# A change to a kernel

A Trainium2 kernel in raw Bass. Each change is traced through the code before it is run; then its result is given, and at the end why.

## The inputs

The reference program's inputs, by name, type and shape:

~~~text
x: float32 [8, 512, 2048]
ctx_4096: float32 [8, 512, 2048]
g_xattn: float32 [1]
g_ffn: float32 [1]
L0_ffn_W_base: float32 [2048, 2048]
L0_ffn_b_base: float32 [2048]
L0_ffn_W_gate: float32 [8, 2048]
L0_ffn_W_thr: float32 [2048]
L0_ffn_b_thr: float32 [1]
L0_ffn_A_w: float32 [8, 16, 2048]
L0_ffn_B_w: float32 [8, 2048, 16]
~~~

## The kernel

This version passes the check below. Parts that the changes do not touch are left out, as marked.

~~~python
import concourse.bass as bass
from concourse import mybir
from contextlib import ExitStack
import numpy as np
B, L, D = 8, 512, 2048
C = 512
HALF = L // 2
TT = L // 128
NCH = D // C
STEPS = B * NCH
CT = C // 128
TOPK = int(2 * np.log(L))
EPS = 1e-5
ROWS = B * L // 128
E, R = 8, 16
KD = D // 128
NG = E * R + E + 1
# ... lines 18 to 20 left out
ER, EI, EIZ, ERZM, ERZP, OR, OI = range(7)
FWD = 7 * 2 * 128
INV = 4 * HALF
TABLE = FWD + INV + 128
# ... lines 25 to 39 left out
def newton(dve, step, done, sqrt_done, sqrt_n, var, std, tmp, mean, scale, bias, factor):
    ALU = mybir.AluOpType
    dve.wait_ge(sqrt_done, sqrt_n)
    dve.reciprocal(scale[:, :], std[:, :]).then_inc(step, 1)
    dve.wait_ge(step, done + 1)
    dve.tensor_tensor(tmp[:, :], scale[:, :], scale[:, :], ALU.mult).then_inc(step, 1)
    dve.wait_ge(step, done + 2)
    dve.tensor_tensor(tmp[:, :], tmp[:, :], var[:, :], ALU.mult).then_inc(step, 1)
    dve.wait_ge(step, done + 3)
    dve.tensor_scalar(tmp[:, :], tmp[:, :], -0.5 * factor, 1.5 * factor, ALU.mult, ALU.add).then_inc(step, 1)
    dve.wait_ge(step, done + 4)
    dve.tensor_tensor(scale[:, :], scale[:, :], tmp[:, :], ALU.mult).then_inc(step, 1)
    dve.wait_ge(step, done + 5)
    dve.scalar_tensor_tensor(out=bias[:, :], in0=mean, scalar=-1.0, in1=scale[:, :],
                             op0=ALU.mult, op1=ALU.mult).then_inc(step, 1)
def flamingo_kernel(nc, x, ctx_v, g_xattn, g_ffn, w_base, b_base, w_gate, w_thr, b_thr, a_w, b_w,
                    tables, out):
    f32, f16 = mybir.dt.float32, mybir.dt.float16
    ALU, ACT, AX = mybir.AluOpType, mybir.ActivationFunctionType, mybir.AxisListType
    ds = bass.ds
    x2 = nc.dram_tensor("x2_scratch", (B, L, D), f32, kind="Internal").ap()
    x_t = x.rearrange("b (k p) c -> b p k c", p=128)
    v_t = ctx_v.rearrange("b (k p) c -> b p k c", p=128)
    x2_t = x2.rearrange("b (k p) c -> b p k c", p=128)
    x_rows = x.rearrange("b (k p) c -> (b k) p c", p=128)
    x2_rows = x2.rearrange("b (k p) c -> (b k) p c", p=128)
    out_rows = out.rearrange("b (k p) c -> (b k) p c", p=128)
    whole = ExitStack()
    with whole:
        def sem(name):
            return whole.enter_context(nc.semaphore(name))
# ... lines 71 to 123 stand in the diff
            table = sb("table", [128, FWD + INV])
            fwd = table[:, 0:FWD].rearrange("p (a j g) -> p a j g", a=7, j=2)
            inv = table[:, FWD:FWD + INV].rearrange("p (a q) -> p a q", a=4)
            xt = sb("xt", [128, 2, TT, C])
            qf = sb("qf", [128, TT, C])
            vt = sb("vt", [128, 2, TT, C])
# ... lines 130 to 134 left out
            prod_b = sb("prod_b", [128, 4, C])
            halves = sb("halves", [128, CT, C])
            corr = sb("corr", [128, CT, C])
            top = sb("top", [128, CT, 16])
            neg_max, w_sum, w_inv = sb("neg_max", [128, CT]), sb("w_sum", [128, CT]), sb("w_inv", [128, CT])
            w_time = sb("w_time", [128, TT, C])
# ... lines 141 to 155 stand in the diff
            corr_ready, top_ready, exp_made, w_made, w_scaled = (sem("corr_ready"), sem("top_ready"), sem("exp_made"),
                                                                 sem("w_made"), sem("w_scaled"))
            w_turned, w_copied, wspec_made, wspec_copied = (sem("w_turned"), sem("w_copied"), sem("wspec_made"),
                                                            sem("wspec_copied"))
            term_made, term_added, dc_added, out_made, out_used = (sem("term_made"), sem("term_added"), sem("dc_added"),
# ... lines 161 to 179 stand in the diff
            Q_TABLES = [ER, EIZ, ERZM, OR, OI]
            @block.sync
            def _(sp):
                def load_v(i, par):
                    if least(i) >= 2:
                        sp.wait_ge(v_made, 8 * (i - 1))
                    b, c = i // NCH, (i % NCH) * C
                    sp.nop(nofuse=True)
                    sp.dma_start(vt[:, par, :, :], v_t[b, :, :, ds(c, C)]).then_inc(v_loaded[par], 16)
                    sp.dma_start(v_last[:, par, :], ctx_v[b, L - 1:L, ds(c, C)].to_broadcast([128, C]))\
                      .then_inc(v_loaded[par], 16)
                def load_x(i, par):
                    if least(i) >= 2:
                        sp.wait_ge(q_folded, 4 * (i - 1))
# ... lines 194 to 228 stand in the diff
                    for n in range(8):
                        if n < 4:
                            if least(i) >= 1:
# ... lines 232 to 239 left out
                        for j in range(2):
                            rhs = vt[:, par, 2 + j, :] if n < 4 else kf[:, j + (2 if tab >= OR else 0), :]
                            mm = pe.matmul(back[n % 4][:, :], fwd[:, tab, j, :], rhs, start=(j == 0), stop=(j == 1))
                        mm.then_inc(v_made, 1)
                def q_spectra(i):
                    for n in range(5):
# ... lines 246 to 256 left out
                        for j in range(2):
                            mm = pe.matmul(front[n % 3][:, :], fwd[:, tab, j, :], qf[:, j + (2 if tab >= OR else 0), :],
                                           start=(j == 0), stop=(j == 1))
                        mm.then_inc(q_made, 1)
                def turn_w(c):
                    for j in range(TT):
# ... lines 263 to 266 left out
                        for ct in range(CT):
                            if j == 0:
                                pe.wait_ge(w_scaled, 4 * c + ct + 1)
                            mm = pe.transpose(back[j][:, ct * 128:(ct + 1) * 128], corr[:, ct, j * 128:(j + 1) * 128],
                                              ident[:, :])
                        mm.then_inc(w_turned, 1)
                def w_spectra(c):
                    for k in range(10):
# ... lines 275 to 283 left out
                        for j in range(2):
                            mm = pe.matmul(front[(5 + k) % 3][:, :], fwd[:, tab, j, :], w_time[:, 2 * y + j, :],
                                           start=(j == 0), stop=(j == 1))
                        mm.then_inc(wspec_made, 1)
                def correlate(i):
                    pe.wait_ge(prod_made, 2 * (i + 1))
                    for ct in range(CT):
# ... lines 291 to 294 left out
                        for o in range(2):
                            for k in range(2):
                                slot = o + 2 * k
                                mm = pe.matmul(back[ct][:, o * HALF:(o + 1) * HALF],
                                               prod_a[:, slot, ct * 128:(ct + 1) * 128], inv[:, slot, :],
                                               start=(k == 0), stop=(k == 1))
                        mm.then_inc(corr_made, 1)
                def out_tiles(c):
                    for j in range(TT):
# ... lines 304 to 309 left out
                        if j == 0:
                            pe.wait_ge(dc_added, 3 * c + 2)
                        if j == 2:
                            pe.wait_ge(dc_added, 3 * c + 3)
                        h, p = OUT_ORDER[j] // 2, OUT_ORDER[j] % 2
                        for slot in range(4):
                            mm = pe.matmul(back[j][:, :], inv[:, slot, p * 128:(p + 1) * 128], spec_o[:, h, slot, :],
                                           start=(slot == 0), stop=(slot == 3))
                        mm.then_inc(out_made, 1)
# ... lines 319 to 325 stand in the diff
                        turn_w(i - 1)
                        w_spectra(i - 1)
                    if most(i) < STEPS:
                        correlate(i)
                    if most(i) + 1 < STEPS:
                        v_spectra(i + 1, 1 - par)
                    if least(i) >= 1:
                        out_tiles(i - 1)
                steps(pe, step)
            @block.scalar
# ... lines 336 to 345 stand in the diff
                    for n in range(8):
                        act.wait_ge(v_made, 8 * i + n + 1)
                        to = (spec_v1 if n < 4 else spec_v)[:, par, n % 4, :]
                        act.activation(to, back[n % 4][:, :], ACT.Copy).then_inc(v_copied, 1)
                def copy_w(c):
                    if least(c) >= 1:
                        act.wait_ge(wspec_made, 10 * c)
                    for j in range(TT):
                        act.wait_ge(w_turned, 4 * c + j + 1)
                        act.activation(w_time[:, j, :], back[j][:, :], ACT.Copy).then_inc(w_copied, 1)
# ... lines 356 to 362 left out
                def copy_halves(i):
                    if least(i) >= 1:
                        act.wait_ge(w_made, 4 * i)
                    for ct in range(CT):
                        act.wait_ge(corr_made, 4 * i + ct + 1)
                        act.activation(halves[:, ct, :], back[ct][:, :], ACT.Copy).then_inc(halves_copied, 1)
                def weigh(i):
                    act.wait_ge(top_ready, 1 + 4 * i)
                    for ct in range(CT):
                        act.activation(halves[:, ct, :], corr[:, ct, :], ACT.Exp, bias=neg_max[:, ct:ct + 1])\
                           .then_inc(exp_made, 1)
                    act.wait_ge(top_ready, 4 * (i + 1))
# ... lines 375 to 386 stand in the diff
                        normalise(i + 1, 1 - par)
                        copy_v(i + 1, 1 - par)
                    if most(i) < STEPS:
                        weigh(i)
                steps(act, step)
            @block.vector
            def _(dve):
# ... lines 394 to 428 left out
                def top_k(i):
# ... lines 430 to 432 left out
                    for ct in range(CT):
                        e, o = halves[:, ct, 0:HALF], halves[:, ct, HALF:C]
                        dve.wait_ge(halves_copied, 4 * i + ct + 1)
                        dve.tensor_tensor(corr[:, ct, 0:HALF], e, o, ALU.add).then_inc(corr_ready, 1)
                        dve.tensor_tensor(corr[:, ct, HALF:C], e, o, ALU.subtract).then_inc(corr_ready, 1)
                    base = 20 * i
                    for ct in range(CT):
                        dve.wait_ge(corr_ready, base + 2 * ct + 2)
                        dve.nop(nofuse=True)
                        dve.max(top[:, ct, 0:8], corr[:, ct, :]).then_inc(corr_ready, 1)
                    dve.wait_ge(corr_ready, base + 12)
                    dve.tensor_scalar(neg_max[:, :], top[:, :, 0], -1.0, None, ALU.mult).then_inc(top_ready, 1)
# ... lines 445 to 447 left out
                    for ct in range(CT):
                        dve.wait_ge(corr_ready, base + 12 + ct + 1)
                        dve.nop(nofuse=True)
                        dve.max(top[:, ct, 8:16], prod_b[:, ct, :]).then_inc(corr_ready, 1)
                    for ct in range(CT):
                        dve.wait_ge(corr_ready, base + 16 + ct + 1)
                        dve.wait_ge(exp_made, 4 * i + ct + 1)
                        dve.scalar_tensor_tensor(out=corr[:, ct, :], in0=corr[:, ct, :], scalar=top[:, ct, TOPK - 1:TOPK],
                                                 in1=halves[:, ct, :], op0=ALU.is_ge, op1=ALU.mult,
# ... lines 457 to 484 stand in the diff
                def prepare_v(i, par):
                    pool.wait_ge(v_loaded[par], 32 * (i // 2 + 1))
                    if least(i) >= 1:
# ... lines 488 to 492 left out
                    for j in range(4):
                        pool.tensor_tensor(kf[:, j, :], vt[:, par, j % 2, :], vt[:, par, 2 + j % 2, :],
                                           ALU.add if j < 2 else ALU.subtract).then_inc(k_folded, 1)
                def fold_q(i, par):
                    if least(i) >= 1:
                        pool.wait_ge(q_made, 5 * i)
                    pool.wait_ge(x_normed, 4 * (i + 1))
                    for j in range(4):
                        pool.tensor_tensor(qf[:, j, :], xt[:, par, j % 2, :], xt[:, par, 2 + j % 2, :],
                                           ALU.add if j < 2 else ALU.subtract).then_inc(q_folded, 1)
                def sum_qk(i):
                    pool.wait_ge(q_used, 5 * (i + 1))
                    pool.tensor_tensor(prod_a[:, 0:2, :], prod_a[:, 0:2, :], prod_b[:, 0:2, :], ALU.add)\
# ... lines 506 to 518 stand in the diff
                        pool.wait_ge(term_made, 12 * c + made)
                        if own:
                            pool.wait_ge(term_added, 8 * c + own)
                        pool.tensor_tensor(to, to, term[:, t % 3], sign).then_inc(term_added, 1)
                        if t in (1, 7):
                            if t == 1:
# ... lines 525 to 542 stand in the diff
        with ExitStack() as s:
            def sb(name, shape, dt=f32):
                return s.enter_context(nc.sbuf_tensor(name, shape, dt))
            w_hi, w_lo = sb("w_hi", [128, KD, D], f16), sb("w_lo", [128, KD, D], f16)
            ag_hi, ag_lo = sb("ag_hi", [128, KD, NG], f16), sb("ag_lo", [128, KD, NG], f16)
# ... lines 548 to 554 stand in the diff
            var, std, tmp = sb("var2", [128, ROWS]), sb("std2", [128, ROWS]), sb("tmp2", [128, ROWS])
            thr_b, out_gate = sb("thr_b", [128, 1]), sb("out_gate", [128, 1])
            logit = sb("logit", [128, NG])
            lmax, esum, erec, wsum, wzero = (sb(n, [128, 1]) for n in ("lmax", "esum", "erec", "wsum", "wzero"))
            thr = sb("thr", [128, 1])
            gate = sb("gate", [128, E])
            hw = sb("hw", [128, E * R])
            hwt_hi, hwt_lo = sb("hwt_hi", [128, 128], f16), sb("hwt_lo", [128, 128], f16)
            row_loaded = [sem("wrow_loaded0"), sem("wrow_loaded1")]
            small_loaded, b_loaded = sem("small_loaded"), sem("b_loaded")
            wt_made, wt_hi, wt_lo = sem("wt_made"), sem("wt_hi"), sem("wt_lo")
            ln2_step, ln2_sqrt, bias_ready = sem("ln2_step"), sem("ln2_sqrt"), sem("bias_ready")
# ... lines 567 to 579 left out
            with nc.Block() as block:
                @block.sync
                def _(sp):
                    sp.dma_start(bias[:, :], b_base.rearrange("(a n) -> a n", a=1).to_broadcast([128, D])).then_inc(small_loaded, 16)
                    sp.dma_start(thr_b[:, :], b_thr.to_broadcast([128, 1])).then_inc(small_loaded, 16)
                    b_view = norm[:, :].rearrange("p (n e r) -> p n e r", e=E, r=R)
                    for e in range(E):
                        sp.dma_start(b_view[:, :, e, :], b_w[e].rearrange("(n p) r -> p n r", p=128)).then_inc(b_loaded, 16)
                    for n in range(JOBS):
                        if n >= 2:
                            sp.wait_ge(wt_made, 4 * (n - 1))
                        if n < NW:
                            sp.dma_start(row[:, n % 2, :], w_base[n * 128:(n + 1) * 128, :]).then_inc(row_loaded[n % 2], 16)
                        elif n == NW:
                            sp.dma_start(row[:, n % 2, :], a_w.rearrange("e r d -> (e r) d")).then_inc(row_loaded[n % 2], 16)
                        else:
                            sp.dma_start(row[0:E, n % 2, :], w_gate).then_inc(row_loaded[n % 2], 16)
                            sp.dma_start(row[E:E + 1, n % 2, :], w_thr.rearrange("(a n) -> a n", a=1)).then_inc(row_loaded[n % 2], 16)
                @block.tensor
                def _(pe):
                    for n in range(JOBS):
                        pe.wait_ge(row_loaded[n % 2], 16 * (n // 2 + 1) + (16 if n == JOBS - 1 else 0))
                        rows = 128 if n <= NW else E + 1
                        for q in range(4):
# ... lines 604 to 607 left out
                            for k in range(4):
                                d = (4 * q + k) * 128
                                mm = pe.transpose(view[:, k, :], row[0:rows, n % 2, d:d + 128], ident[0:rows, 0:rows])
                            mm.then_inc(wt_made, 1)
                    pe.wait_ge(b_loaded, 16 * E)
                    for q in range(4):
# ... lines 614 to 616 left out
                        for k in range(4):
                            mm = pe.transpose(bank[g % 8][:, k * 128:(k + 1) * 128], norm[:, (4 * q + k) * 128:(4 * q + k + 1) * 128],
# ... lines 619 to 621 left out
                def _(act):
                    for g in range(4 * JOBS + 4):
                        act.wait_ge(wt_made, g + 1)
                        if g < 4 * JOBS:
                            to, view = weight_target(g // 4, g % 4, 0), weight_bank(g // 4, g % 4)
                        else:
                            q = g - 4 * JOBS
                            to, view = b_hi[:, q * 512:(q + 1) * 512], bank[g % 8][:, :]
                        act.activation(to, view, ACT.Copy, scale=W_SCALE).then_inc(wt_hi, 1)
                    act.wait_ge(ln2_step, 1)
                    act.activation(std[:, :], var[:, :], ACT.Sqrt).then_inc(ln2_sqrt, 1)
                @block.vector
                def _(dve):
# ... lines 635 to 648 left out
                    dve.tensor_scalar(var[:, :], mv[:, :, 1], EPS, None, ALU.add).then_inc(ln2_step, 1)
                    newton(dve, ln2_step, 1, ln2_sqrt, 1, var, std, tmp, mv[:, :, 0], ln2_scale, ln2_bias, N_SCALE)
                    dve.wait_ge(small_loaded, 32)
                    dve.tensor_scalar(bias[:, :], bias[:, :], gates[:, 1:2], None, ALU.mult).then_inc(bias_ready, 1)
                    dve.tensor_scalar(out_gate[:, :], gates[:, 1:2], DESCALE, None, ALU.mult).then_inc(bias_ready, 1)
                    dve.tensor_scalar(thr_b[:, :], thr_b[:, :], -1.0, None, ALU.mult).then_inc(bias_ready, 1)
            x2_loaded = [sem("x2_loaded0"), sem("x2_loaded1")]
            out_stored = [sem("out_stored0"), sem("out_stored1")]
            normed, turned, nt_hi_made, nt_lo_made = sem("normed"), sem("turned"), sem("nt_hi_made"), sem("nt_lo_made")
# ... lines 658 to 663 stand in the diff
            FLOOP = (2, ROWS - 2)
            def fleast(i):
                return i if isinstance(i, int) else FLOOP[0]
            def fmost(i):
                return i if isinstance(i, int) else FLOOP[1] - 1
# ... lines 669 to 676 left out
            with nc.Block() as block:
                @block.sync
                def _(sp):
                    def load(i, par):
                        if fleast(i) >= 2:
                            sp.wait_ge(out_stored[par], 16 * (i // 2))
                        sp.nop(nofuse=True)
                        sp.dma_start(row[:, par, :], x2_rows[i]).then_inc(x2_loaded[par], 16)
                    def step(i, par):
                        if fmost(i) + 1 < ROWS:
                            load(i + 1, 1 - par)
                        sp.wait_ge(out_ready, 4 * (i + 1))
                        sp.nop(nofuse=True)
                        sp.dma_start(out_rows[i], row[:, par, :]).then_inc(out_stored[par], 16)
                    load(0, 0)
                    tiles(sp, step)
                    for par in range(2):
                        sp.wait_ge(out_stored[par], 16 * ROWS // 2)
                @block.tensor
                def _(pe):
                    def turn(i):
                        pe.wait_ge(normed, i + 1)
                        for q in range(4):
                            if q >= 2 or fleast(i) >= 1:
                                pe.wait_ge(nt_hi_made, 4 * i + q - 1)
                                pe.wait_ge(nt_lo_made, 4 * i + q - 1)
                            for k in range(4):
# ... lines 704 to 733 stand in the diff
                            cols = slice(o * 512, (o + 1) * 512)
                            pe.matmul(dense[o][:, :], hwt_hi[:, :], b_hi[:, cols], start=False, stop=False)
                            pe.matmul(dense[o][:, :], hwt_hi[:, :], b_lo[:, cols], start=False, stop=False)
# ... lines 737 to 746 stand in the diff
                @block.scalar
                def _(act):
                    def normalise(i, par):
                        act.wait_ge(x2_loaded[par], 16 * (i // 2 + 1))
                        if fleast(i) >= 1:
# ... lines 752 to 763 stand in the diff
                        if fleast(i) >= 1:
                            act.wait_ge(gate_step, GATE_OPS * i)
                        act.activation(logit[:, :], logit_bank[:, 0:NG], ACT.Copy, scale=DESCALE)\
# ... lines 767 to 773 left out
                    def hw_hi(i):
                        if fleast(i) >= 1:
                            act.wait_ge(dense_made, 4 * i)
                        act.wait_ge(hw_turned, i + 1)
                        act.activation(hwt_hi[:, :], hw_bank[:, 0:128], ACT.Copy).then_inc(hwt_hi_made, 1)
                    def step(i, par):
# ... lines 780 to 800 stand in the diff
                        def chain(op):
                            op.then_inc(gate_step, 1)
# ... lines 803 to 823 left out
                    def hw_lo(i):
                        if fleast(i) >= 1:
                            dve.wait_ge(dense_made, 4 * i)
                        dve.wait_ge(hwt_hi_made, i + 1)
                        dve.tensor_tensor(hwt_lo[:, :], hw_bank[:, 0:128], hwt_hi[:, :], ALU.subtract).then_inc(hwt_lo_made, 1)
                    def finish(i, par):
                        dve.wait_ge(bias_added, i + 1)
                        for o in range(4):
                            cols = slice(o * 512, (o + 1) * 512)
                            dve.wait_ge(dense_made, 4 * i + o + 1)
                            dve.scalar_tensor_tensor(out=row[:, par, cols], in0=dense[o][:, :], scalar=out_gate[:, :],
# ... lines 835 to 845 stand in the diff
                    def step(i, par):
                        pool.wait_ge(normed, i + 1)
                        pool.tensor_tensor(row[:, par, :], row[:, par, :], bias[:, :], ALU.add).then_inc(bias_added, 1)
                    pool.wait_ge(bias_ready, 3)
                    tiles(pool, step)
# ... lines 851 to 865 left out
~~~

## The check

Each version is built for the chip and then run in the instruction-level simulator with its race detector on. The run must end, and the outputs must be finite and agree with the reference within bounds. A version can fail by a data race, a semaphore race, a deadlock, NaN or inf, wrong values, a read of memory that it has not written, or a refusal by the build. The simulator fills memory that was never written with NaN and refuses most reads of bytes that still belong to an earlier tile.

## Change 1, to the kernel above

~~~diff
--- before.py
+++ after.py
@@ -71,53 +71,11 @@
         def keep(name, shape, dt=f32):
             return whole.enter_context(nc.sbuf_tensor(name, shape, dt))
         ident = keep("ident", [128, 128])
-        ln1_scale, ln1_bias = keep("ln1_scale", [128, ROWS]), keep("ln1_bias", [128, ROWS])
+        gates_raw = keep("gates_raw", [128, 2])
         x2_stats = keep("x2_stats", [128, ROWS, NCH, 6])
         gates = keep("gates", [128, 2])
         bank = [whole.enter_context(nc.psum_tensor(f"bank{n}", [128, 512], f32)) for n in range(8)]
         ident_loaded, gates_loaded, gates_ready = sem("ident_loaded"), sem("gates_loaded"), sem("gates_ready")
-        NB0 = 4
-        with ExitStack() as s:
-            xrow = s.enter_context(nc.sbuf_tensor("xrow", [128, NB0, D], f32))
-            stats = s.enter_context(nc.sbuf_tensor("stats", [128, ROWS, NCH, 6], f32))
-            mv = s.enter_context(nc.sbuf_tensor("mv", [128, ROWS, 2], f32))
-            var, std, tmp = (s.enter_context(nc.sbuf_tensor(n, [128, ROWS], f32)) for n in ("var", "std", "tmp"))
-            row_loaded = [sem(f"row_loaded{n}") for n in range(NB0)]
-            row_used, ln1_step, ln1_sqrt = sem("row_used"), sem("ln1_step"), sem("ln1_sqrt")
-            block = s.enter_context(nc.Block())
-            @block.sync
-            def _(sp):
-                sp.dma_start(ident[:, :], tables[:, FWD + INV:TABLE]).then_inc(ident_loaded, 16)
-                sp.dma_start(gates[:, 0:1], g_xattn.to_broadcast([128, 1])).then_inc(gates_loaded, 16)
-                sp.dma_start(gates[:, 1:2], g_ffn.to_broadcast([128, 1])).then_inc(gates_loaded, 16)
-                for n in range(NB0):
-                    sp.dma_start(xrow[:, n, :], x_rows[n]).then_inc(row_loaded[n], 16)
-                with sp.Fori(1, ROWS // NB0) as m:
-                    for n in range(NB0):
-                        sp.wait_ge(row_used, (m - 1) * NB0 + n + 1)
-                        sp.nop(nofuse=True)
-                        sp.dma_start(xrow[:, n, :], x_rows[m * NB0 + n]).then_inc(row_loaded[n], 16)
-            @block.scalar
-            def _(act):
-                act.wait_ge(gates_loaded, 32)
-                act.activation(gates[:, :], gates[:, :], ACT.Tanh).then_inc(gates_ready, 1)
-                act.wait_ge(ln1_step, 1)
-                act.activation(std[:, :], var[:, :], ACT.Sqrt).then_inc(ln1_sqrt, 1)
-            @block.vector
-            def _(dve):
-                with dve.Fori(0, ROWS // NB0) as m:
-                    for n in range(NB0):
-                        dve.wait_ge(row_loaded[n], 16 * (m + 1))
-                        for q in range(NCH):
-                            op = dve.bn_stats(stats[:, m * NB0 + n, q, :], xrow[:, n, q * C:(q + 1) * C])
-                        op.then_inc(row_used, 1)
-                dve.wait_ge(row_used, ROWS)
-                for r in range(ROWS):
-                    op = dve.bn_aggr(mv[:, r, :], stats[:, r, :, :].rearrange("p a b -> p (a b)"))
-                op.then_inc(row_used, 1)
-                dve.wait_ge(row_used, ROWS + 1)
-                dve.tensor_scalar(var[:, :], mv[:, :, 1], EPS, None, ALU.add).then_inc(ln1_step, 1)
-                newton(dve, ln1_step, 1, ln1_sqrt, 1, var, std, tmp, mv[:, :, 0], ln1_scale, ln1_bias, 1.0)
         with ExitStack() as s:
             def sb(name, shape, dt=f32):
                 return s.enter_context(nc.sbuf_tensor(name, shape, dt))
@@ -141,15 +99,21 @@
             spec_w = sb("spec_w", [128, 2, 5, C])
             spec_o = sb("spec_o", [128, 2, 4, C])
             term = sb("term", [128, 3, 2, C])
-            xres = sb("xres", [128, 2, TT, C])
-            v_dc = sb("v_dc", [1, 2, C])
+            xres = sb("xres", [128, TT, C])
+            xstat = sb("xstat", [128, TT, C])
+            x_stats = sb("x_stats", [128, TT, NCH, 6])
+            mv, var, std, tmp = sb("mv", [128, TT, 2]), sb("var", [128, TT]), sb("std", [128, TT]), sb("tmp", [128, TT])
+            ln1_scale, ln1_bias = sb("ln1_scale", [128, TT]), sb("ln1_bias", [128, TT])
+            v_dc = sb("v_dc", [1, C])
             dc_factor = sb("dc_factor", [1, 128])
             front, back = bank[0:3], bank[3:7]
             table_loaded, dc_factor_set = sem("table_loaded"), sem("dc_factor_set")
             x_loaded = [sem("x_loaded0"), sem("x_loaded1")]
             v_loaded = [sem("v_loaded0"), sem("v_loaded1")]
-            res_loaded = [sem("res_loaded0"), sem("res_loaded1")]
-            x2_stored = [sem("x2_stored0"), sem("x2_stored1")]
+            res_loaded, dc_loaded, x2_stored = sem("res_loaded"), sem("dc_loaded"), sem("x2_stored")
+            xstat_loaded, xstat_used = sem("xstat_loaded"), sem("xstat_used")
+            ln1_var, ln1_sqrt, ln1_ready = sem("ln1_var"), sem("ln1_sqrt"), sem("ln1_ready")
+            mv_made, ln1_step = sem("mv_made"), sem("ln1_step")
             x_normed, q_folded, v_shifted, k_folded = sem("x_normed"), sem("q_folded"), sem("v_shifted"), sem("k_folded")
             q_made, q_used, v_made, v_copied = sem("q_made"), sem("q_used"), sem("v_made"), sem("v_copied")
             prod_made, corr_made, halves_copied = sem("prod_made"), sem("corr_made"), sem("halves_copied")
@@ -161,19 +125,19 @@
                                                                    sem("out_made"), sem("out_used"))
             x2_reduced = sem("x2_reduced")
             block = s.enter_context(nc.Block())
-            LOOP = (2, STEPS - 2)
+            LOOP, TURN = (2, STEPS - 6), NCH
             def least(i):
                 return i if isinstance(i, int) else LOOP[0]
             def most(i):
                 return i if isinstance(i, int) else LOOP[1] - 1
-            def steps(eng, step, after=None):
+            def steps(eng, step):
                 for i in range(LOOP[0]):
-                    step(i, i % 2)
-                with eng.Fori(0, (LOOP[1] - LOOP[0]) // 2) as m:
-                    for u in range(2):
-                        step(2 * m + (LOOP[0] + u), u)
+                    step(i, i % 2, i % NCH)
+                with eng.Fori(0, (LOOP[1] - LOOP[0]) // TURN) as m:
+                    for u in range(LOOP[0], LOOP[0] + TURN):
+                        step(TURN * m + u, u % 2, u % NCH)
                 for i in range(LOOP[1], STEPS + 1):
-                    step(i, i % 2)
+                    step(i, i % 2, i % NCH)
             OUT_ORDER = [2, 3, 0, 1]
             W_TABLES = [ER, ERZP, OR, EIZ, OI]
             V_TABLES = [ER, OR, EI, OI]
@@ -194,35 +158,48 @@
                     b, c = i // NCH, (i % NCH) * C
                     sp.nop(nofuse=True)
                     sp.dma_start(xt[:, par, :, :], x_t[b, :, :, ds(c, C)]).then_inc(x_loaded[par], 16)
-                def load_res(i, par):
-                    if least(i) >= 2:
-                        sp.wait_ge(x2_stored[par], 16 * (i // 2))
-                        sp.nop(nofuse=True)
-                        sp.wait_ge(dc_added, 3 * (i - 1))
+                def load_res(i):
+                    if least(i) >= 1:
+                        sp.wait_ge(x2_stored, 16 * i)
                     b, c = i // NCH, (i % NCH) * C
                     sp.nop(nofuse=True)
-                    sp.dma_start(xres[:, par, :, :], x_t[b, :, :, ds(c, C)]).then_inc(res_loaded[par], 16)
-                    sp.dma_start(v_dc[:, par, :], ctx_v[b, L - 1:L, ds(c, C)]).then_inc(res_loaded[par], 16)
-                def store(i, par):
+                    sp.dma_start(xres[:, :, :], x_t[b, :, :, ds(c, C)]).then_inc(res_loaded, 16)
+                    sp.dma_start(v_dc[:, :], ctx_v[b, L - 1:L, ds(c, C)]).then_inc(dc_loaded, 16)
+                def store(i):
                     sp.wait_ge(x2_reduced, 4 * (i + 1))
                     b, c = i // NCH, (i % NCH) * C
                     sp.nop(nofuse=True)
-                    sp.dma_start(x2_t[b, :, :, ds(c, C)], xres[:, par, :, :]).then_inc(x2_stored[par], 16)
+                    sp.dma_start(x2_t[b, :, :, ds(c, C)], xres[:, :, :]).then_inc(x2_stored, 16)
                 sp.dma_start(table[:, :], tables[:, 0:FWD + INV]).then_inc(table_loaded, 16)
-                for i in range(2):
-                    load_v(i, i)
-                    load_x(i, i)
-                def step(i, par):
-                    if most(i) < STEPS:
-                        load_res(i, par)
+                def load_stats(n):
+                    if least(n) >= 1:
+                        sp.wait_ge(xstat_used, n)
+                    sp.nop(nofuse=True)
+                    b, c = n // NCH, (n % NCH) * C
+                    sp.dma_start(xstat[:, :, :], x_t[b, :, :, ds(c, C)]).then_inc(xstat_loaded, 16)
+                load_stats(0)
+                load_v(0, 0)
+                load_x(0, 0)
+                for n in range(1, NCH):
+                    load_stats(n)
+                sp.dma_start(ident[:, :], tables[:, FWD + INV:TABLE]).then_inc(ident_loaded, 16)
+                sp.dma_start(gates_raw[:, 0:1], g_xattn.to_broadcast([128, 1])).then_inc(gates_loaded, 16)
+                sp.dma_start(gates_raw[:, 1:2], g_ffn.to_broadcast([128, 1])).then_inc(gates_loaded, 16)
+                load_v(1, 1)
+                load_x(1, 1)
+                load_stats(NCH)
+                def step(i, par, phase):
+                    if least(i) >= 1:
+                        load_res(i - 1)
                     if most(i) + 2 < STEPS:
                         load_v(i + 2, par)
                         load_x(i + 2, par)
-                    if least(i) >= 1:
-                        store(i - 1, 1 - par)
+                    if most(i) + NCH + 1 < STEPS:
+                        load_stats(i + NCH + 1)
+                    if least(i) >= 1:
+                        store(i - 1)
                 steps(sp, step)
-                for par in range(2):
-                    sp.wait_ge(x2_stored[par], 16 * STEPS // 2)
+                sp.wait_ge(x2_stored, 16 * STEPS)
             @block.tensor
             def _(pe):
                 def v_spectra(i, par):
@@ -319,7 +296,7 @@
                 pe.wait_ge(table_loaded, 16)
                 pe.wait_ge(ident_loaded, 16)
                 v_spectra(0, 0)
-                def step(i, par):
+                def step(i, par, phase):
                     if most(i) < STEPS:
                         q_spectra(i)
                     if least(i) >= 1:
@@ -336,10 +313,10 @@
             def _(act):
                 def normalise(i, par):
                     act.wait_ge(x_loaded[par], 16 * (i // 2 + 1))
+                    act.wait_ge(ln1_ready, i // NCH + 1)
                     for t in range(TT):
-                        row = (i // NCH) * TT + t
-                        act.activation(xt[:, par, t, :], xt[:, par, t, :], ACT.Identity, bias=ln1_bias[:, ds(row, 1)],
-                                       scale=ln1_scale[:, ds(row, 1)]).then_inc(x_normed, 1)
+                        act.activation(xt[:, par, t, :], xt[:, par, t, :], ACT.Identity, bias=ln1_bias[:, t:t + 1],
+                                       scale=ln1_scale[:, t:t + 1]).then_inc(x_normed, 1)
                 def copy_v(i, par):
                     if least(i) >= 2:
                         act.wait_ge(term_made, 12 * (i - 1))
@@ -375,12 +352,20 @@
                     for ct in range(CT):
                         act.activation(corr[:, ct, :], corr[:, ct, :], ACT.Copy, scale=w_inv[:, ct:ct + 1])\
                            .then_inc(w_scaled, 1)
+                def deviation(b):
+                    act.wait_ge(ln1_var, b + 1)
+                    act.activation(std[:, :], var[:, :], ACT.Sqrt).then_inc(ln1_sqrt, 1)
+                act.wait_ge(gates_loaded, 32)
+                act.activation(gates[:, :], gates_raw[:, :], ACT.Tanh).then_inc(gates_ready, 1)
+                deviation(0)
                 normalise(0, 0)
                 copy_v(0, 0)
-                def step(i, par):
+                def step(i, par, phase):
                     if least(i) >= 1:
                         copy_w(i - 1)
                         copy_wspec(i - 1)
+                    if phase == NCH - 2 and most(i) + NCH < STEPS:
+                        deviation(i // NCH + 1)
                     if most(i) < STEPS:
                         copy_halves(i)
                     if most(i) + 1 < STEPS:
@@ -457,28 +442,58 @@
                                                  accum_out=w_sum[:, ct:ct + 1]).then_inc(w_made, 1)
                     dve.wait_ge(w_made, 4 * (i + 1))
                     dve.reciprocal(w_inv[:, :], w_sum[:, :]).then_inc(top_ready, 3)
-                def residual(c, par):
-                    dve.wait_ge(res_loaded[par], 32 * (c // 2 + 1))
+                def residual(c):
+                    dve.wait_ge(res_loaded, 16 * (c + 1))
                     row, chunk = (c // NCH) * TT, c % NCH
                     for j in range(TT):
                         t = OUT_ORDER[j]
                         dve.wait_ge(out_made, 4 * c + j + 1)
-                        dve.scalar_tensor_tensor(out=xres[:, par, t, :], in0=back[j][:, :], scalar=gates[:, 0:1],
-                                                 in1=xres[:, par, t, :], op0=ALU.mult, op1=ALU.add).then_inc(out_used, 1)
+                        dve.scalar_tensor_tensor(out=xres[:, t, :], in0=back[j][:, :], scalar=gates[:, 0:1],
+                                                 in1=xres[:, t, :], op0=ALU.mult, op1=ALU.add).then_inc(out_used, 1)
                     for j in range(TT):
                         t = OUT_ORDER[j]
                         dve.wait_ge(out_used, 4 * c + j + 1)
-                        dve.bn_stats(x2_stats[:, row + t, chunk, :], xres[:, par, t, :]).then_inc(x2_reduced, 1)
-                def step(i, par):
+                        dve.bn_stats(x2_stats[:, row + t, chunk, :], xres[:, t, :]).then_inc(x2_reduced, 1)
+                def take_stats(n, chunk):
+                    dve.wait_ge(xstat_loaded, 16 * (n + 1))
+                    for t in range(TT):
+                        op = dve.bn_stats(x_stats[:, t, chunk, :], xstat[:, t, :])
+                    op.then_inc(xstat_used, 1)
+                def variance(b):
+                    dve.wait_ge(xstat_used, NCH * (b + 1))
+                    dve.nop(nofuse=True)
+                    for t in range(TT):
+                        op = dve.bn_aggr(mv[:, t, :], x_stats[:, t, :, :].rearrange("p a b -> p (a b)"))
+                    op.then_inc(mv_made, 1)
+                    dve.wait_ge(mv_made, b + 1)
+                    dve.tensor_scalar(var[:, :], mv[:, :, 1], EPS, None, ALU.add).then_inc(ln1_var, 1)
+                def scales(b):
+                    newton(dve, ln1_step, 6 * b, ln1_sqrt, b + 1, var, std, tmp, mv[:, :, 0], ln1_scale, ln1_bias, 1.0)
+                    dve.wait_ge(ln1_step, 6 * (b + 1))
+                    dve.tensor_copy(tmp[:, :], ln1_bias[:, :]).then_inc(ln1_ready, 1)
+                def step(i, par, phase):
                     if most(i) < STEPS:
                         q_times_k(i, par)
+                    more = most(i) + NCH + 1 < STEPS
+                    if more:
+                        take_stats(i + NCH + 1, (phase + 1) % NCH)
+                    if more and phase == NCH - 2:
+                        variance(i // NCH + 1)
                     if least(i) >= 1:
                         v_times_w(i - 1, 1 - par)
                     if most(i) < STEPS:
                         top_k(i)
                     if least(i) >= 1:
-                        residual(i - 1, 1 - par)
+                        residual(i - 1)
+                    if more and phase == NCH - 2:
+                        dve.wait_ge(x_normed, 4 * (i + 2))
+                        scales(i // NCH + 1)
+                for n in range(NCH):
+                    take_stats(n, n)
+                variance(0)
+                scales(0)
                 dve.wait_ge(gates_ready, 1)
+                take_stats(NCH, 0)
                 steps(dve, step)
             @block.gpsimd
             def _(pool):
@@ -506,13 +521,13 @@
                         .then_inc(prod_made, 1)
                     pool.tensor_tensor(prod_a[:, 2:4, :], prod_a[:, 2:4, :], prod_b[:, 2:4, :], ALU.subtract)\
                         .then_inc(prod_made, 1)
-                def sum_vw(c, par):
+                def sum_vw(c):
                     o1r, o1i, o0r, o0i = spec_o[:, 1, 0:2, :], spec_o[:, 1, 2:4, :], spec_o[:, 0, 0:2, :], spec_o[:, 0, 2:4, :]
                     todo = [(o1r, ALU.add, 2, 0), (o1i, ALU.subtract, 4, 0), (o0r, ALU.add, 6, 0),
                             (o0i, ALU.subtract, 8, 0), (o0r, ALU.add, 9, 3), (o0i, ALU.add, 10, 4),
                             (o0r, ALU.add, 11, 5), (o0i, ALU.subtract, 12, 6)]
-                    pool.wait_ge(res_loaded[par], 32 * (c // 2 + 1))
-                    dc_row = v_dc[:, par, :].rearrange("p (a c) -> p a c", c=128)
+                    pool.wait_ge(dc_loaded, 16 * (c + 1))
+                    dc_row = v_dc[:, :].rearrange("p (a c) -> p a c", c=128)
                     pool.tensor_tensor(dc_row, dc_row, dc_factor[:, :].rearrange("p (a c) -> p a c", a=1).to_broadcast([1, CT, 128]),
                                        ALU.mult).then_inc(dc_added, 1)
                     for t, (to, sign, made, own) in enumerate(todo):
@@ -525,18 +540,18 @@
                                 pool.wait_ge(dc_added, 3 * c + 1)
                             pool.wait_ge(term_added, 8 * c + t + 1)
                             dc = spec_o[0:1, 1 if t == 1 else 0, 0, :]
-                            pool.tensor_tensor(dc, dc, v_dc[:, par, :], ALU.add).then_inc(dc_added, 1)
+                            pool.tensor_tensor(dc, dc, v_dc[:, :], ALU.add).then_inc(dc_added, 1)
                 pool.memset(dc_factor[:, :], float(L)).then_inc(dc_factor_set, 1)
                 pool.wait_ge(dc_factor_set, 1)
                 prepare_v(0, 0)
                 fold_q(0, 0)
-                def step(i, par):
+                def step(i, par, phase):
                     if most(i) < STEPS:
                         sum_qk(i)
                     if most(i) + 1 < STEPS:
                         prepare_v(i + 1, 1 - par)
                     if least(i) >= 1:
-                        sum_vw(i - 1, 1 - par)
+                        sum_vw(i - 1)
                     if most(i) + 1 < STEPS:
                         fold_q(i + 1, 1 - par)
                 steps(pool, step)
@@ -548,7 +563,7 @@
             b_hi, b_lo = sb("b_hi", [128, D], f16), sb("b_lo", [128, D], f16)
             row = sb("row", [128, 2, D])
             norm = sb("norm", [128, D])
-            nt_hi, nt_lo = sb("nt_hi", [128, 2, KD, 128], f16), sb("nt_lo", [128, 2, KD, 128], f16)
+            nt_hi, nt_lo = sb("nt_hi", [128, KD, 128], f16), sb("nt_lo", [128, KD, 128], f16)
             bias = sb("bias", [128, D])
             ln2_scale, ln2_bias = sb("ln2_scale", [128, ROWS]), sb("ln2_bias", [128, ROWS])
             mv = sb("mv2", [128, ROWS, 2])
@@ -658,6 +673,7 @@
             logits_made, logits_copied, exps_made, gate_step = (sem("logits_made"), sem("logits_copied"),
                                                                 sem("exps_made"), sem("gate_step"))
             hw_turned, hwt_hi_made, hwt_lo_made = sem("hw_turned"), sem("hwt_hi_made"), sem("hwt_lo_made")
+            base_made = sem("base_made")
             bias_added, dense_made, out_ready = sem("bias_added"), sem("dense_made"), sem("out_ready")
             dense, turn_bank, logit_bank, hw_bank = bank[0:4], bank[4:6], bank[6], bank[7]
             GATE_OPS = 11
@@ -704,30 +720,32 @@
                                 d = (4 * q + k) * 128
                                 mm = pe.transpose(turn_bank[q % 2][:, k * 128:(k + 1) * 128], norm[:, d:d + 128], ident[:, :])
                             mm.then_inc(turned, 1)
-                    def logits(i, par):
+                    def logits(i):
                         if fleast(i) >= 1:
                             pe.wait_ge(logits_copied, i)
                         pe.wait_ge(nt_hi_made, 4 * (i + 1))
                         pe.wait_ge(nt_lo_made, 4 * (i + 1))
                         acc = logit_bank[:, 0:NG]
                         for k in range(KD):
-                            pe.matmul(acc, nt_hi[:, par, k, :], ag_hi[:, k, :], start=(k == 0), stop=False)
-                            pe.matmul(acc, nt_hi[:, par, k, :], ag_lo[:, k, :], start=False, stop=False)
-                            mm = pe.matmul(acc, nt_lo[:, par, k, :], ag_hi[:, k, :], start=False, stop=(k == KD - 1))
+                            pe.matmul(acc, nt_hi[:, k, :], ag_hi[:, k, :], start=(k == 0), stop=False)
+                            pe.matmul(acc, nt_hi[:, k, :], ag_lo[:, k, :], start=False, stop=False)
+                            mm = pe.matmul(acc, nt_lo[:, k, :], ag_hi[:, k, :], start=False, stop=(k == KD - 1))
                         mm.then_inc(logits_made, 1)
-                    def base(i, par):
+                    def base(i):
                         for k in range(KD):
                             for n, (a, w) in enumerate(((nt_hi, w_hi), (nt_hi, w_lo), (nt_lo, w_hi))):
                                 for o in range(4):
                                     if k == 0 and n == 0 and fleast(i) >= 1:
                                         pe.wait_ge(out_ready, 4 * (i - 1) + o + 1)
-                                    pe.matmul(dense[o][:, :], a[:, par, k, :], w[:, k, o * 512:(o + 1) * 512],
-                                              start=(k == 0 and n == 0), stop=False)
-                    def experts(i):
+                                    mm = pe.matmul(dense[o][:, :], a[:, k, :], w[:, k, o * 512:(o + 1) * 512],
+                                                   start=(k == 0 and n == 0), stop=False)
+                        mm.then_inc(base_made, 1)
+                    def turn_hw(i):
                         pe.wait_ge(gate_step, GATE_OPS * (i + 1))
                         if fleast(i) >= 1:
                             pe.wait_ge(hwt_lo_made, i)
                         pe.transpose(hw_bank[:, 0:128], hw[:, :], ident[:, :]).then_inc(hw_turned, 1)
+                    def experts(i):
                         pe.wait_ge(hwt_hi_made, i + 1)
                         pe.wait_ge(hwt_lo_made, i + 1)
                         for o in range(4):
@@ -737,10 +755,11 @@
                             pe.matmul(dense[o][:, :], hwt_lo[:, :], b_hi[:, cols], start=False, stop=True)\
                               .then_inc(dense_made, 1)
                     def step(i, par):
-                        logits(i, par)
+                        logits(i)
+                        base(i)
+                        turn_hw(i)
                         if fmost(i) + 1 < ROWS:
                             turn(i + 1)
-                        base(i, par)
                         experts(i)
                     turn(0)
                     tiles(pe, step)
@@ -752,12 +771,12 @@
                             act.wait_ge(turned, 4 * i)
                         act.activation(norm[:, :], row[:, par, :], ACT.Identity, bias=ln2_bias[:, ds(i, 1)],
                                        scale=ln2_scale[:, ds(i, 1)]).then_inc(normed, 1)
-                    def turned_hi(i, par):
-                        if fleast(i) >= 2:
-                            act.wait_ge(dense_made, 4 * (i - 1))
+                    def turned_hi(i):
+                        if fleast(i) >= 1:
+                            act.wait_ge(base_made, i)
                         for q in range(4):
                             act.wait_ge(turned, 4 * i + q + 1)
-                            act.activation(nt_hi[:, par, 4 * q:4 * q + 4, :].rearrange("p k t -> p (k t)"),
+                            act.activation(nt_hi[:, 4 * q:4 * q + 4, :].rearrange("p k t -> p (k t)"),
                                            turn_bank[q % 2][:, :], ACT.Copy).then_inc(nt_hi_made, 1)
                     def gating(i):
                         act.wait_ge(logits_made, i + 1)
@@ -780,21 +799,22 @@
                         gating(i)
                         if fmost(i) + 1 < ROWS:
                             normalise(i + 1, 1 - par)
-                            turned_hi(i + 1, 1 - par)
                         hw_hi(i)
+                        if fmost(i) + 1 < ROWS:
+                            turned_hi(i + 1)
                     normalise(0, 0)
-                    turned_hi(0, 0)
+                    turned_hi(0)
                     tiles(act, step)
                 @block.vector
                 def _(dve):
-                    def turned_lo(i, par):
-                        if fleast(i) >= 2:
-                            dve.wait_ge(dense_made, 4 * (i - 1))
+                    def turned_lo(i):
+                        if fleast(i) >= 1:
+                            dve.wait_ge(base_made, i)
                         for q in range(4):
                             dve.wait_ge(nt_hi_made, 4 * i + q + 1)
-                            dve.tensor_tensor(nt_lo[:, par, 4 * q:4 * q + 4, :].rearrange("p k t -> p (k t)"),
+                            dve.tensor_tensor(nt_lo[:, 4 * q:4 * q + 4, :].rearrange("p k t -> p (k t)"),
                                               turn_bank[q % 2][:, :],
-                                              nt_hi[:, par, 4 * q:4 * q + 4, :].rearrange("p k t -> p (k t)"),
+                                              nt_hi[:, 4 * q:4 * q + 4, :].rearrange("p k t -> p (k t)"),
                                               ALU.subtract).then_inc(nt_lo_made, 1)
                     def gating(i):
                         done = [0]
@@ -835,11 +855,11 @@
                                                      in1=row[:, par, cols], op0=ALU.mult, op1=ALU.add).then_inc(out_ready, 1)
                     def step(i, par):
                         gating(i)
+                        hw_lo(i)
                         if fmost(i) + 1 < ROWS:
-                            turned_lo(i + 1, 1 - par)
-                        hw_lo(i)
+                            turned_lo(i + 1)
                         finish(i, par)
-                    turned_lo(0, 0)
+                    turned_lo(0)
                     tiles(dve, step)
                 @block.gpsimd
                 def _(pool):
~~~

### Trace

1. Hunks in order.
- The first block (LN1 statistics over all rows, ident and gate loads, tanh) is removed, and `gates_raw` is added.
- `xres` and `v_dc` lose their parity dimension. New: `xstat`, `x_stats`, `mv`, `var`, `std`, `tmp`, and `ln1_scale`/`ln1_bias` as [128, TT]. Semaphores: single `res_loaded`, `dc_loaded`, `x2_stored`, plus `xstat_*`, `ln1_*` and `mv_made`.
- LOOP becomes (2, 26) with TURN 4 and a `phase` argument.
- SP: `load_res(i-1)`, `store(i-1)`, `load_stats`, and the moved ident and gate loads.
- PE: a signature only.
- ACT: `normalise` indexes by t and waits on `ln1_ready`. `deviation` and tanh are added.
- DVE: `residual`, `take_stats`, `variance`, `scales`.
- Pool: `sum_vw` on `dc_loaded` and the single `v_dc`.
- Last phase: `nt_hi`/`nt_lo` single, `base_made`, `turn_hw` split off, and reordered steps on PE, ACT and DVE.

2. Loop shape. STEPS=32. Python steps 0 and 1, then 24/4=6 trips with u=2..5, then 26..32. Parity is u%2 and phase is u%4 = 2,3,0,1, both right because i=4m+u. `most(i)`=25 gives 25+5=30<32 and 25+2<32, so no guard is cut inside the loop.

3. Space. `xres` gives back 8 KiB and `xstat` takes 8 KiB. `v_dc` gives back 2 KiB. `x_stats` adds 384 bytes and the small tiles under 200. The kept `ln1` pair drops 256 bytes and `gates_raw` adds 8. The total falls. Phase two only shrinks. Semaphores: 11 removed, 11 added.

4. Do the statistics cover the right chunks? `take_stats` runs n=0..3, then 4 with chunk 0, then n=i+5 with chunk (phase+1)%4. Step 0 gives n=5 chunk 1; step 2 gives n=7 chunk 3; step 26 gives n=31 chunk 3; step 27 gives none. SP loads the same sequence under the same guard. `variance(i // NCH + 1)` at i=2 waits `xstat_used` 8, which n=7 has just reached. At i=26 it is batch 7, waiting for 32. In `x_t`, k is t, matching the old rows. Counts and values agree.

5. Buffer `xstat`: `load_stats(n)` waits `xstat_used` n, incremented by the last `bn_stats` of n-1. DVE is a strict FIFO by the Trainium skill's TensorE page. Only one load is in flight on `xstat_loaded`, so 16*(n+1) means that load has landed, which meets the DMA page's warning about shared semaphores.

6. Does DVE see its own results? `bn_aggr` is preceded by the `xstat_used` wait, and `mv` is read after `mv_made`. The VectorE page says a same-engine read after write needs a semaphore; `newton` has one after each op. It makes six increments, so `6 * b` is the right base. `scales` waits 6*(b+1) before `tensor_copy` reads `ln1_bias`. That copy signals `ln1_ready` after both results are complete.

7. Can `scales(b)` overwrite factors still in use? At i=2, b=1: `dve.wait_ge(x_normed, 4 * (i + 2))` is 16, so `normalise(0..3)` are done. `normalise(4)` waits `ln1_ready` 2. At i=26 it is 112, tiles 0..27, and tile 28 needs 8. Both directions are closed. `std` is rewritten only after `ln1_var` b+1, which DVE issues after batch b-1's newton. `var` is rewritten after DVE has seen `ln1_sqrt` b.

8. Does the statistics chain deadlock? Start: SP's loads 1..3 need only DVE's takes. Gates and ident follow. ACT does tanh, then `deviation(0)` after `ln1_var` 1. DVE waits `ln1_sqrt` 1. `load_stats(4)` needs `xstat_used` 4, already reached. Step i=2: ACT runs `copy_w(1)`, `copy_wspec(1)`, then waits `ln1_var` 2. DVE offers it after `q_times_k(2)` and take 7. Load 7 follows `load_res(1)` (store 0 from step 1), `load_v(4)` (`v_made` 24, from PE step 1) and `load_x(4)` (`q_folded` 12, Pool step 1). All come from the previous step. DVE's closing wait on `x_normed` 16 needs ACT's `normalise(3)`, which needs `ln1_ready` 1 and `copy_halves(2)`, neither of which needs that later DVE work. ACT and DVE guards both fire at 2, 6, ..., 26. Waits left out in `prepare_v` and the spectra are unchanged, and their producers keep their order. No cycle is visible.

9. Single `xres` and `v_dc`. `load_res(c)` waits `x2_stored` 16*c. `store(c-1)` was issued after `x2_reduced` 4*c, so residual and bn_stats of c-1 are over. Could Pool still be reading `v_dc`? Residual needed all `out_made` of c-1, and PE waits `dc_added` 3(c-1)+3 at j==2, so all three Pool ops are complete. The dropped direct `dc_added` wait is covered. SP step i issues `load_res(i-1)` before waiting for its reduction; step 32 loads and stores tile 31. The final wait of 512 equals 32 stores.

10. Moved loads. PE keeps `pe.wait_ge(ident_loaded, 16)`. ACT waits 32 on `gates_loaded` for both columns of `gates_raw`. DVE keeps `gates_ready` before `residual`. Every new tile has its writer before its first reader.

11. Single `nt_hi`/`nt_lo`. `turned_hi(i)` waits `base_made` i, so `logits(i-1)` and `base(i-1)` are complete, since matmuls complete in program order. DVE's reads of `nt_hi` for i-1 are covered too: `logits(i-1)` waited `nt_lo_made` 4*i. `turned_lo` has the same wait, and `experts` reads only `hwt` and `b`. The increment sits on the last matmul, k=15, n=2, o=3.

12. Order in the last phase, i=0. PE: logits 0, base 0, turn_hw 0 (`gate_step` 11), turn 1, experts 0. ACT: gating 0, normalise 1 (`turned` 4, met), hw_hi 0, turned_hi 1. DVE: gating 0, hw_lo 0, turned_lo 1, finish 0. `turn(1)` at q=2 needs `nt_hi_made` and `nt_lo_made` 5. ACT and DVE reach these after `hw_hi`/`hw_lo`, which need only turn_hw 0. Had ACT kept turned_hi before hw_hi, DVE's hw_lo would stall; the new order avoids that. Experts 0 then feeds finish 0, and base 1 waits `out_ready`. At i=31 turning is skipped on all three engines.

13. PSUM. The open groups in `dense` (banks 0..3) span transposes into banks 7, 4 and 5. `first_mm` clears only its own bank and quadrants, so the sums survive. `turn(i)` waits 4i+q-1 on both copies, which frees bank q%2. `turn_hw` waits `hwt_lo_made` i, after both readers.

14. Weighing. No fault was found. The riskiest new access is `scales` overwriting `ln1_scale`/`ln1_bias` while ACT normalises, closed by `dve.wait_ge(x_normed, 4 * (i + 2))`. Next is the single `nt_hi`, closed by `act.wait_ge(base_made, i)`. The remaining doubt lies in hidden waits. The forecast is that the version passes.

Verdict before the run: it passes the check (chance of passing: 87 in 100).

### Result

The version passed the check.

## Why change 1 passed

A near version deadlocked:

~~~text
DeadlockException: Deadlock detected!
simulate(): machine quiescent with 14 timeline(s) still parked — deadlock:
  The program has branches, so an instruction said to be still to come may never run.
  Core 0: ACT is stuck at I-2161 (Activation, kernel.py:318): ln1_ready (Sem116) is 1 and must be >= 2. Everything found on this core that adds to it has run; DVE I-2681 (TensorCopy, kernel.py:472) is the last in program order.
  Core 0: PL is stuck at I-4352 (TensorTensor, kernel.p
~~~

From that version to this one:

~~~diff
--- before.py
+++ after.py
@@ -126,5 +126,5 @@
             x2_reduced = sem("x2_reduced")
             block = s.enter_context(nc.Block())
-            LOOP, TURN = (2, STEPS - 2), NCH
+            LOOP, TURN = (2, STEPS - 6), NCH
             def least(i):
                 return i if isinstance(i, int) else LOOP[0]
@@ -462,4 +462,5 @@
                 def variance(b):
                     dve.wait_ge(xstat_used, NCH * (b + 1))
+                    dve.nop(nofuse=True)
                     for t in range(TT):
                         op = dve.bn_aggr(mv[:, t, :], x_stats[:, t, :, :].rearrange("p a b -> p (a b)"))
~~~

The easiest place to break is the loop bound. Inside the `Fori`, `most(i)` returns `LOOP[1] - 1`, so each Python guard is decided once for every trip.

With `LOOP, TURN = (2, STEPS - 6), NCH` the bound is 26 and `most(i)` is 25. `most(i) + NCH + 1 < STEPS` is 30 < 32, and the `deviation` guard is 29 < 32. Each trip therefore contains the stats load, `take_stats`, `variance`, `deviation` and `scales`. The unrolled step 26 prepares batch 7 (31 < 32). The 24 looped steps divide into 6 trips of 4.

With `STEPS - 2` the loop also divides evenly (28 / 4 = 7), but `most(i)` is 29. The guards become 34 < 32 and 33 < 32, so the loop emits none of this work. Python steps 0 and 1 have phases 0 and 1, and from step 30 the guards fail too. Only `scales(0)` remains. The other line that differs, `dve.nop(nofuse=True)` in `variance`, adds nothing to `ln1_ready`, so it cannot supply the missing increment.

That fits the message: `ln1_ready` is 1 and must be >= 2, every increment found has run, and the last is a DVE TensorCopy. The stuck activation is likely in `normalise(4)`. The rule comes from the code's `most` helper, and the message confirms its effect. The run was in the simulator; the chip is not run.

The trace in hindsight. The forecast was right. Step 2 decided it: `most(i)` is 25, and 25+5=30<32 keeps the statistics work in the loop. Step 4 confirmed the last batch, with n=31 at step 26 and `xstat_used` 32. Step 8 confirmed that the ACT and DVE guards fire together at 2, 6, ..., 26. The trace ranked overwriting the scales as the riskiest access and left the loop bound out of its last step, although step 2 had closed it. Steps 8 and 14 leave unprinted waits as a doubt; the result settles it for this simulator run only.

To carry over. When a device loop's body is chosen by Python guards on its largest index, evaluate each guard at that bound. Check that every producer a later wait needs is emitted in the loop or the unrolled steps, especially when work is prefetched several steps ahead.
